# Deeper input prefetch in the normalise-and-route block: four group buffers, four-group loop turns, and expert weight loads moved between groups

A Trainium2 kernel in raw Bass, reviewed for correctness before it was run.

## The reference

~~~python
import numpy as np
import jax
import jax.numpy as jnp
def _softmax(x, axis=-1):
    return jax.nn.softmax(x, axis=axis)
def _gelu(x):
    return jax.nn.gelu(x, approximate=True)
def _silu(x):
    return jax.nn.silu(x)
def _sigmoid(x):
    return jax.nn.sigmoid(x)
def _layernorm(x, axis=-1, eps=1e-05):
    m = jnp.mean(x, axis=axis, keepdims=True)
    v = jnp.var(x, axis=axis, keepdims=True)
    return (x - m) / jnp.sqrt(v + eps)
def _scatter_add(tgt, idx, src, axis=0):
    return tgt.at[idx].add(src)
def _segment_sum(src, seg, n):
    return jax.ops.segment_sum(src, seg, n)
kernel_name = 'mk_recurrent_d1_jaxref_r4_35f635'
def setup_inputs(seed: int=0):
    np.random.seed(seed)
    _w = jnp.asarray
    def _L0_attn_setup():
        import jax, jax.numpy as jnp
        import numpy as np
        DIM = 256
        HID = int(DIM * 1.5)
        GHID = int(DIM * 2)
        K = 4
        ALPHA_LOG_SCALE = -8.0
        def _rmsnorm(x, gamma):
            n = jnp.linalg.norm(x, axis=-1, keepdims=True)
            return gamma * jnp.sqrt(jnp.asarray(x.shape[-1], x.dtype)) * (x / n)
        def _causal_depthwise_conv(x, w, b):
            xc = jnp.transpose(x, (0, 2, 1))
            xc = jnp.pad(xc, ((0, 0), (0, 0), (K - 1, 0)))
            y = jax.lax.conv_general_dilated(xc, w, window_strides=(1,), padding='VALID', dimension_numbers=('NCH', 'OIH', 'NCH'), feature_group_count=w.shape[0])
            y = y + b[None, :, None]
            return jnp.transpose(y, (0, 2, 1))
        def _linear_scan(alpha, x):
            def combine(c1, c2):
                a1, b1 = c1
                a2, b2 = c2
                return (a1 * a2, a2 * b1 + b2)
            _, h = jax.lax.associative_scan(combine, (alpha, x), axis=1)
            return h
        key = jax.random.key(seed)
        ks = jax.random.split(key, 8)
        N, T = (4, 512)
        x = jax.random.normal(ks[0], (N, T, DIM), jnp.float32)
        W_in = jax.random.normal(ks[1], (2 * HID, DIM), jnp.float32) * DIM ** (-0.5)
        conv_w = jax.random.normal(ks[2], (HID, 1, K), jnp.float32) * 0.25
        conv_b = jnp.zeros((HID,), jnp.float32)
        W_gates = jax.random.normal(ks[3], (2 * HID, HID), jnp.float32) * HID ** (-0.5)
        b_gates = jnp.zeros((2 * HID,), jnp.float32)
        forget_base = jnp.linspace(-4.323, -9.0, HID, dtype=jnp.float32)
        W_out = jax.random.normal(ks[4], (DIM, HID), jnp.float32) * HID ** (-0.5)
        W_grow = jax.random.normal(ks[5], (2 * GHID, DIM), jnp.float32) * DIM ** (-0.5)
        W_shrink = jax.random.normal(ks[6], (DIM, GHID), jnp.float32) * GHID ** (-0.5)
        gamma1 = jnp.ones((DIM,), jnp.float32)
        gamma2 = jnp.ones((DIM,), jnp.float32)
        return {'x': x, 'gamma1': gamma1, 'W_in': W_in, 'conv_w': conv_w, 'conv_b': conv_b, 'W_gates': W_gates, 'b_gates': b_gates, 'forget_base': forget_base, 'W_out': W_out, 'gamma2': gamma2, 'W_grow': W_grow, 'W_shrink': W_shrink}
    _L0_attn_in = _L0_attn_setup()
    def _L0_ffn_setup():
        import jax, jax.numpy as jnp
        import numpy as np
        B, T, D, E, H, K = (4, 512, 256, 8, 512, 2)
        key = jax.random.key(seed)
        k0, k1, k2, k3 = jax.random.split(key, 4)
        x = jax.random.normal(k0, (B, T, D), dtype=jnp.float32)
        router_w = jax.random.normal(k1, (E, D), dtype=jnp.float32) * D ** (-0.5)
        w1 = jax.random.normal(k2, (E, D, H), dtype=jnp.float32) * D ** (-0.5)
        w2 = jax.random.normal(k3, (E, H, D), dtype=jnp.float32) * H ** (-0.5)
        return {'x': x, 'router_w': router_w, 'w1': w1, 'w2': w2}
    _L0_ffn_in = _L0_ffn_setup()
    _d = {'L0_attn_x': _L0_attn_in['x'], 'L0_attn_gamma1': _L0_attn_in['gamma1'], 'L0_attn_W_in': _L0_attn_in['W_in'], 'L0_attn_conv_w': _L0_attn_in['conv_w'], 'L0_attn_conv_b': _L0_attn_in['conv_b'], 'L0_attn_W_gates': _L0_attn_in['W_gates'], 'L0_attn_b_gates': _L0_attn_in['b_gates'], 'L0_attn_forget_base': _L0_attn_in['forget_base'], 'L0_attn_W_out': _L0_attn_in['W_out'], 'L0_attn_gamma2': _L0_attn_in['gamma2'], 'L0_attn_W_grow': _L0_attn_in['W_grow'], 'L0_attn_W_shrink': _L0_attn_in['W_shrink'], 'L0_ffn_router_w': _L0_ffn_in['router_w'], 'L0_ffn_w1': _L0_ffn_in['w1'], 'L0_ffn_w2': _L0_ffn_in['w2']}
    _x0 = _d['L0_attn_x']
    _d['L0_attn_x'] = jax.random.normal(jax.random.fold_in(jax.random.key(seed), 1), (8, 1024, 256), dtype=_x0.dtype)
    del _x0
    return _d
def reference(L0_attn_x, L0_attn_gamma1, L0_attn_W_in, L0_attn_conv_w, L0_attn_conv_b, L0_attn_W_gates, L0_attn_b_gates, L0_attn_forget_base, L0_attn_W_out, L0_attn_gamma2, L0_attn_W_grow, L0_attn_W_shrink, L0_ffn_router_w, L0_ffn_w1, L0_ffn_w2):
    def _L0_attn_ref(x, gamma1, W_in, conv_w, conv_b, W_gates, b_gates, forget_base, W_out, gamma2, W_grow, W_shrink):
        import jax, jax.numpy as jnp
        import numpy as np
        DIM = 256
        HID = int(DIM * 1.5)
        GHID = int(DIM * 2)
        K = 4
        ALPHA_LOG_SCALE = -8.0
        def _rmsnorm(x, gamma):
            n = jnp.linalg.norm(x, axis=-1, keepdims=True)
            return gamma * jnp.sqrt(jnp.asarray(x.shape[-1], x.dtype)) * (x / n)
        def _causal_depthwise_conv(x, w, b):
            xc = jnp.transpose(x, (0, 2, 1))
            xc = jnp.pad(xc, ((0, 0), (0, 0), (K - 1, 0)))
            y = jax.lax.conv_general_dilated(xc, w, window_strides=(1,), padding='VALID', dimension_numbers=('NCH', 'OIH', 'NCH'), feature_group_count=w.shape[0])
            y = y + b[None, :, None]
            return jnp.transpose(y, (0, 2, 1))
        def _linear_scan(alpha, x):
            def combine(c1, c2):
                a1, b1 = c1
                a2, b2 = c2
                return (a1 * a2, a2 * b1 + b2)
            _, h = jax.lax.associative_scan(combine, (alpha, x), axis=1)
            return h
        xn = _rmsnorm(x, gamma1)
        u = jnp.einsum('btd,hd->bth', xn, W_in)
        gate, v = jnp.split(u, 2, axis=-1)
        v = _causal_depthwise_conv(v, conv_w, conv_b)
        g = jnp.einsum('bth,gh->btg', v, W_gates) + b_gates
        forget, inp = jnp.split(g, 2, axis=-1)
        log_alpha = ALPHA_LOG_SCALE * jax.nn.softplus(forget_base) * jax.nn.sigmoid(forget)
        alpha = jnp.exp(log_alpha)
        beta = jnp.sqrt(1.0 - alpha ** 2 + 1e-06)
        xg = beta * jax.nn.sigmoid(inp) * v
        h = _linear_scan(alpha, xg)
        hawk_out = jnp.einsum('bth,dh->btd', jax.nn.gelu(gate, approximate=False) * h, W_out)
        x = x + hawk_out
        xn2 = _rmsnorm(x, gamma2)
        grow = jnp.einsum('btd,gd->btg', xn2, W_grow)
        gate2, v2 = jnp.split(grow, 2, axis=-1)
        mlp = jnp.einsum('btg,dg->btd', jax.nn.gelu(gate2, approximate=False) * v2, W_shrink)
        return x + mlp
    def _L0_ffn_ref(x, router_w, w1, w2):
        import jax, jax.numpy as jnp
        import numpy as np
        B, T, D, E, H, K = (4, 512, 256, 8, 512, 2)
        Bb, Tt, Dd = x.shape
        N = Bb * Tt
        logits = jnp.einsum('btd,ed->bte', x, router_w)
        top_vals, top_idx = jax.lax.top_k(logits, K)
        top_w = jax.nn.softmax(top_vals, axis=-1)
        xf = x.reshape(N, Dd)
        h = jnp.einsum('nd,edh->enh', xf, w1)
        h = jnp.square(jax.nn.relu(h))
        y = jnp.einsum('enh,ehd->end', h, w2)
        idx_f = top_idx.reshape(N, K)
        w_f = top_w.reshape(N, K)
        y_sel = y[idx_f, jnp.arange(N)[:, None]]
        out = jnp.einsum('nk,nkd->nd', w_f, y_sel)
        return out.reshape(Bb, Tt, Dd)
    x = L0_attn_x
    xn = _layernorm(x, axis=-1)
    s = _L0_attn_ref(xn, L0_attn_gamma1, L0_attn_W_in, L0_attn_conv_w, L0_attn_conv_b, L0_attn_W_gates, L0_attn_b_gates, L0_attn_forget_base, L0_attn_W_out, L0_attn_gamma2, L0_attn_W_grow, L0_attn_W_shrink)
    g = _silu(_L0_ffn_ref(xn, L0_ffn_router_w, L0_ffn_w1, L0_ffn_w2))
    x = x + s * g
    return x
_drawn_inputs = setup_inputs
def setup_inputs(seed=0):
    import zlib
    import numpy as np
    out = dict(_drawn_inputs(seed))
    spreads = {'L0_attn_gamma1': (1.0, 0.2),
     'L0_attn_conv_b': (0.0, 0.1),
     'L0_attn_b_gates': (0.0, 0.535),
     'L0_attn_gamma2': (1.0, 0.2)}
    factors = {}
    for name, (base, spread) in spreads.items():
        noise = np.random.default_rng([zlib.crc32(name.encode()), seed]).standard_normal(out[name].shape)
        drawn = base * np.exp(spread * noise) if base else spread * noise
        out[name] = jnp.asarray(drawn.astype(out[name].dtype))
    for name, factor in factors.items():
        out[name] = (out[name] * factor).astype(out[name].dtype)
    return out
~~~

## The kernel before

This version passed the check below.

Parts that the change does not touch are left out, as marked.

~~~python
from contextlib import ExitStack
import concourse.bass as bass
from concourse import mybir
P = 128
F32 = mybir.dt.float32
F32R = mybir.dt.float32r
BF16 = mybir.dt.bfloat16
U32 = mybir.dt.uint32
I32 = mybir.dt.int32
ALU = mybir.AluOpType
ACT = mybir.ActivationFunctionType
AX_X = mybir.AxisListType.X
ds = bass.ds
LN_EPS = 1e-5
BETA_EPS = 1e-6
ALPHA_LOG_SCALE = -8.0
BIG = 3.0e38
GROUP = 4
RING = 8
class Chain:
    def __init__(self, eng, sem):
        self.eng, self.sem, self.n, self.base = eng, sem, 0, None
    def link(self, ins):
        ins.then_inc(self.sem, 1)
        self.n += 1
        self.eng.wait_ge(self.sem, self.n if self.base is None else self.base + self.n)
    def repeat(self, i, first, per_turn):
        self.base = (i - first) * per_turn
        self.mark = self.n
    def end_turn(self, turns, per_turn):
        assert self.n - self.mark == per_turn, (self.n - self.mark, per_turn)
        self.base = None
        self.n = self.mark + turns * per_turn
def normalise_and_route(nc, sb, t, x, router_w, w1, w2, xn_dram):
    N, D = x.shape
    E, _, H = w1.shape
    NT = N // P
    NG = NT // GROUP
    KD, KH = D // P, H // P
    GC = GROUP * P
    T = t["tiles"]
    WD = KD * H
    x_v = x.rearrange("(g q p) d -> g p q d", q=GROUP, p=P)
    xn_v = xn_dram.rearrange("(g q p) d -> g p q d", q=GROUP, p=P)
    w1_v = w1.rearrange("e (k p) h -> e p k h", p=P)
    w2_v = w2.rearrange("e (k p) d -> e p k d", p=P)
    with ExitStack() as ctx:
        def sem(name):
            return ctx.enter_context(nc.semaphore(name))
        def tile(name, shape, dt=F32):
            return ctx.enter_context(nc.sbuf_tensor(name, shape, dt))
        xa = tile("xa", [P, 2, GROUP, D])
        xn = tile("xn", [P, 2, GROUP, D])
        xT = tile("xT", [P, 2, KD, GC])
        stage1 = tile("stage1", [P, WD])
        stage2 = tile("stage2", [P, WD])
        bn6 = tile("bn6", [P, 2, GROUP, 6])
        mv = tile("mv", [P, 2, GROUP, 2])
        std = tile("std", [P, 2, GROUP])
        sv = tile("sv", [P, 2, GROUP])
        rstd = tile("rstd", [P, 2, GROUP])
        isv = tile("isv", [P, 2, GROUP])
        rrow = tile("rrow", [E, D])
        rT = tile("rT", [P, KD, E])
        eps = tile("eps", [P, 1])
# ... lines 66 to 88 left out
        a_i = tile("a_i", [P, 2, NT], I32)
        b_i = tile("b_i", [P, 2, NT], I32)
        a_f = tile("a_f", [P, 2, NT])
        b_f = tile("b_f", [P, 2, NT])
        ohb = tile("ohb", [P, 2, 2, P], BF16)
        oha = tile("oha", [P, 2, 2, 2, T], BF16)
        texp_f = tile("texp_f", [1, T])
        cmp_e = tile("cmp_e", [1, T, E])
        tokf = tile("tokf", [P, T])
        dexp = tile("dexp", [P, NT])
        den = tile("den", [P, NT])
        spare = tile("spare_1", [1, 1])
        x_in = [sem(f"x_in{j}") for j in range(2)]
        small_in = sem("small_in")
        w1_in, w2_in = sem("w1_in"), sem("w2_in")
        w_hi, w_lo = sem("w_hi"), sem("w_lo")
        pool_const, dve_const = sem("pool_const"), sem("dve_const")
        stats_ready, std_ready = sem("stats_ready"), sem("std_ready")
        xn_ready = sem("xn_ready")
        xn_stored = [sem(f"xn_stored{j}") for j in range(2)]
        xT_psum, xT_ready = sem("xT_psum"), sem("xT_ready")
        rT_psum, rT_ready = sem("rT_psum"), sem("rT_ready")
        lg_psum, logits_copied = sem("lg_psum"), sem("logits_copied")
        chosen_ready, prefix_psum = sem("chosen_ready"), sem("prefix_psum")
        score_gap, gap_exp = sem("score_gap"), sem("gap_exp")
        onehot_ready, onehot_used, perm_psum = sem("onehot_ready"), sem("onehot_used"), sem("perm_psum")
        dve_chain = sem("dve_chain_1")
        routed = sem("routed")
        xT_ps = ctx.enter_context(nc.psum_tensor("xT_ps", [P, 2, KD, GC], F32))
        lg_ps = ctx.enter_context(nc.psum_tensor("lg_ps", [P, 2, GC], F32))
        pf_ps = ctx.enter_context(nc.psum_tensor("pf_ps", [P, 2, NT * E], F32))
        ident = t["ident"]
        block = ctx.enter_context(nc.Block())
        TURNS = NG // 2
        @block.sync
        def _(sp):
            def group_of(view, g):
                return view[g] if isinstance(g, int) else view[ds(g, 1)].rearrange("o p q d -> (o p) q d")
            def expert_in(i):
                for src, dst, landed in ((w1_v, stage1, w1_in), (w2_v, stage2, w2_in)):
                    if not (isinstance(i, int) and i == 0):
                        sp.wait_ge(w_lo, 2 * i)
                    s = group_of(src, i)
                    sp.dma_start(dst[:].rearrange("p (k n) -> p k n", k=s.shape[1]), s).then_inc(landed, 16)
            def turn(i, last):
                for j in range(2):
                    g = 2 * i + j
                    sp.wait_ge(xn_ready, g + 1)
                    sp.dma_start(group_of(xn_v, g), xn[:, j]).then_inc(xn_stored[j], 16)
                    if not last:
                        sp.dma_start(xa[:, j], group_of(x_v, g + 2)).then_inc(x_in[j], 16)
            for j in range(2):
                sp.dma_start(xa[:, j], group_of(x_v, j)).then_inc(x_in[j], 16)
            sp.dma_start(rrow[:], router_w).then_inc(small_in, 16)
            expert_in(0)
            turn(0, False)
            with sp.Fori(1, TURNS - 1) as i:
                expert_in(i)
                turn(i, False)
            expert_in(E - 1)
            turn(TURNS - 1, True)
            for j in range(2):
                sp.wait_ge(xn_stored[j], 16 * TURNS)
        @block.gpsimd
        def _(pool):
            pool.iota(row_f[:], pattern=[[1, P]], base=0, channel_multiplier=0, allow_small_or_imprecise_dtypes=True)
            pool.iota(col_f[:], pattern=[[0, 1]], base=0, channel_multiplier=1, allow_small_or_imprecise_dtypes=True)
            pool.iota(iota_e[:], pattern=[[1, E]], base=-E, channel_multiplier=0, allow_small_or_imprecise_dtypes=True)
            pool.iota(iota_cap[:], pattern=[[P, NT]], base=0, channel_multiplier=0, allow_small_or_imprecise_dtypes=True)
            pool.iota(iota_a[:], pattern=[[1, T]], base=0, channel_multiplier=0, allow_small_or_imprecise_dtypes=True)
            pool.iota(iota_ab[:], pattern=[[1, T]], base=0, channel_multiplier=0, allow_small_or_imprecise_dtypes=True)
            pool.iota(iota_b[:], pattern=[[1, P]], base=0, channel_multiplier=0, allow_small_or_imprecise_dtypes=True)
            pool.iota(iota_t[:], pattern=[[1, NT]], base=0, channel_multiplier=0, allow_small_or_imprecise_dtypes=True)
            pool.memset(ones[:], 1.0)
            pool.memset(zeros_nt[:], 0.0)
            pool.memset(eps[:], LN_EPS).then_inc(pool_const, 1)
            def split_low(i, first):
                for n, (stage, landed) in enumerate(((stage1, w1_in), (stage2, w2_in))):
                    pool.wait_ge(w_hi, 2 * i + n + 1)
                    at = ds(i * 2 * WD + n * WD, WD)
                    pool.tensor_tensor(t["w_lo"][:, at], stage[:], t["w_hi"][:, at].bitcast(F32),
                                       ALU.subtract).then_inc(w_lo, 1)
            with pool.Fori(0, E) as i:
                split_low(i, False)
        @block.scalar
        def _(act):
            def deviations(g, j, first):
                act.wait_ge(stats_ready, g + 1)
                if not first:
                    act.wait_ge(xn_ready, g - 1)
                act.activation(std[:, j], mv[:, j, :, 1], ACT.Sqrt, bias=eps[:])
                act.activation(sv[:, j], mv[:, j, :, 1], ACT.Sqrt).then_inc(std_ready, 1)
            def turn(i, first, last):
                for j in range(2):
                    g = 2 * i + j
                    if not (last and j == 1):
                        deviations(g + 1, 1 - j, first and j == 0)
                    act.wait_ge(xT_psum, g + 1)
                    if not first:
                        act.wait_ge(lg_psum, g - 1)
                    for k in range(KD):
                        ev = act.activation(xT[:, j, k], xT_ps[:, j, k], ACT.Copy)
                    ev.then_inc(xT_ready, 1)
                    stage, landed = ((stage1, w1_in), (stage2, w2_in))[j]
                    act.wait_ge(landed, 16 * (i + 1))
                    act.activation(t["w_hi"][:, ds(i * 2 * WD + j * WD, WD)], stage[:], ACT.Copy).then_inc(w_hi, 1)
            act.wait_ge(pool_const, 1)
            deviations(0, 0, True)
            turn(0, True, False)
            with act.Fori(1, TURNS - 1) as i:
                turn(i, False, False)
            turn(TURNS - 1, False, True)
            act.wait_ge(score_gap, 1)
            act.activation(dexp[:], ix[:], ACT.Exp).then_inc(gap_exp, 1)
        @block.tensor
        def _(pe):
            pe.wait_ge(small_in, 16)
            pe.wait_ge(dve_const, 1)
            for k in range(KD):
                tr = pe.transpose(pf_ps[:, 0, k * E:(k + 1) * E], rrow[:, k * P:(k + 1) * P], ident[0:E, 0:E])
            tr.then_inc(rT_psum, 1)
            def transposes(g, j, first):
                pe.wait_ge(xn_ready, g + 1)
                if not first:
                    pe.wait_ge(xT_ready, g - 1)
                for k in range(KD):
                    for q in range(GROUP):
                        tr = pe.transpose(xT_ps[:, j, k, q * P:(q + 1) * P], xn[:, j, q, k * P:(k + 1) * P], ident[:])
                tr.then_inc(xT_psum, 1)
            def logits(g, j, copied):
                pe.wait_ge(xT_ready, g + 1)
                if copied is not None:
                    pe.wait_ge(logits_copied, copied)
                for q in range(GROUP):
                    for k in range(KD):
                        mm = pe.matmul(lg_ps[:, j, q * E:(q + 1) * E], xT[:, j, k, q * P:(q + 1) * P], rT[:, k],
                                       start=(k == 0), stop=(k == KD - 1))
                mm.then_inc(lg_psum, 1)
            def turn(i, first):
                transposes(2 * i, 0, False)
                logits(2 * i - 1, 1, None if first else 2 * i - 2)
                transposes(2 * i + 1, 1, False)
                logits(2 * i, 0, 2 * i - 1)
            transposes(0, 0, True)
            pe.wait_ge(rT_ready, 1)
            transposes(1, 1, True)
            logits(0, 0, None)
            turn(1, True)
            with pe.Fori(2, TURNS) as i:
                turn(i, False)
            logits(NG - 1, 1, NG - 2)
            pe.wait_ge(chosen_ready, 1)
            pe.matmul(pf_ps[:, 0], tri[:], chosen[:], start=True, stop=True)
            pe.matmul(pf_ps[:, 1], ones[:], chosen[:], start=True, stop=True).then_inc(prefix_psum, 1)
            perm = lg_ps[:, 0, 0:2 * T]
            def place(i, j, n, flags):
                pe.wait_ge(onehot_ready, 2 * i + j + 1)
                for c in range(2):
                    mm = pe.matmul(perm, ohb[:, j, c], oha[:, j, c].rearrange("p v a -> p (v a)"),
                                   start=flags[0] and c == 0, stop=flags[1] and c == 1)
                mm.then_inc(onehot_used, 1)
            place(0, 0, 0, (True, False))
            place(0, 1, 1, (False, False))
            with pe.Fori(1, NT // 2 - 1) as i:
                place(i, 0, 0, (False, False))
                place(i, 1, 0, (False, False))
            place(NT // 2 - 1, 0, 0, (False, False))
            place(NT // 2 - 1, 1, 0, (False, True))
        @block.vector
        def _(dve):
            ch = Chain(dve, dve_chain)
            dve.wait_ge(pool_const, 1)
            dve.tensor_scalar(ident[:], row_f[:], col_f[:], None, ALU.is_equal).then_inc(dve_const, 1)
            dve.tensor_scalar(tri[:], row_f[:], col_f[:], None, ALU.is_gt)
            def stats(g, i, j):
                dve.wait_ge(x_in[j], 16 * (i + 1))
                for q in range(GROUP):
                    ins = dve.bn_stats(bn6[:, j, q], xa[:, j, q])
                ch.link(ins)
                dve.memset(spare[:], 0.0)
                for q in range(GROUP):
                    ins = dve.bn_aggr(mv[:, j, q], bn6[:, j, q])
                ins.then_inc(stats_ready, 1)
            def finish(g, i, j, first):
                dve.wait_ge(std_ready, g + 1)
                dve.reciprocal(rstd[:, j], std[:, j])
                ch.link(dve.reciprocal(isv[:, j], sv[:, j]))
                dve.tensor_tensor(t["r1"][:, ds(g * GROUP, GROUP)], std[:, j], isv[:, j], ALU.mult)
                if not first:
                    dve.wait_ge(xn_stored[j], 16 * i)
                    dve.wait_ge(xT_psum, g - 1)
                for q in range(GROUP):
                    ins = dve.tensor_scalar(xn[:, j, q], xa[:, j, q], mv[:, j, q, 0:1], rstd[:, j, q:q + 1],
                                            ALU.subtract, ALU.mult)
                ins.then_inc(xn_ready, 1)
            def keep_logits(g, j):
                dve.wait_ge(lg_psum, g + 1)
                dve.tensor_copy(logit[:, ds(g * GROUP, GROUP)],
                                lg_ps[:, j, 0:GROUP * E].rearrange("p (q e) -> p q e", q=GROUP)).then_inc(logits_copied, 1)
            stats(0, 0, 0)
            stats(1, 0, 1)
            finish(0, 0, 0, True)
            dve.wait_ge(rT_psum, 1)
            dve.tensor_copy(rT[:], pf_ps[:, 0, 0:KD * E].rearrange("p (k e) -> p k e", k=KD)).then_inc(rT_ready, 1)
            def turn(i, first):
                stats(2 * i + 2, i + 1, 0)
                finish(2 * i + 1, i, 1, first)
                if not first:
                    keep_logits(2 * i - 1, 1)
                stats(2 * i + 3, i + 1, 1)
                finish(2 * i + 2, i + 1, 0, False)
                keep_logits(2 * i, 0)
            n0 = ch.n
            turn(0, True)
            per_turn = ch.n - n0
            with dve.Fori(1, TURNS - 1) as i:
                ch.repeat(i, 1, per_turn)
                turn(i, False)
            ch.end_turn(TURNS - 2, per_turn)
            finish(NG - 1, TURNS - 1, 1, False)
            keep_logits(NG - 3, 1)
            keep_logits(NG - 2, 0)
            keep_logits(NG - 1, 1)
            dve.wait_ge(logits_copied, NG)
            def spread_e(ap):
                return ap.unsqueeze(2).to_broadcast([P, NT, E])
            def spread_t(ap):
                return ap.unsqueeze(1).to_broadcast([P, NT, E])
            score = logit
            for n in range(2):
                ch.link(dve.tensor_reduce(best[n][:], score[:], AX_X, ALU.max))
                ch.link(dve.tensor_tensor(wk[0][:], score[:], spread_e(best[n][:]), ALU.is_equal))
                ch.link(dve.scalar_tensor_tensor(wk[1][:], wk[0][:], float(E), spread_t(iota_e[:]), ALU.mult, ALU.subtract))
# ... lines 322 to 354 left out
            ch.link(dve.tensor_copy(b_f[:], b_i[:]))
            def onehots(i, j, first):
                tt = 2 * i + j
                if not first:
                    dve.wait_ge(onehot_used, tt - 1)
                for c in range(2):
                    dve.tensor_scalar(ohb[:, j, c], iota_b[:], b_f[:, c, ds(tt, 1)], None, ALU.is_equal)
                    dve.tensor_scalar(oha[:, j, c, 0], iota_ab[:], a_f[:, c, ds(tt, 1)], col_f[:], ALU.is_equal, ALU.mult)
                    ins = dve.tensor_scalar(oha[:, j, c, 1], iota_ab[:], a_f[:, c, ds(tt, 1)], iota_t[:, ds(tt, 1)],
                                            ALU.is_equal, ALU.mult)
                ins.then_inc(onehot_ready, 1)
            onehots(0, 0, True)
            onehots(0, 1, True)
            with dve.Fori(1, NT // 2) as i:
                onehots(i, 0, False)
                onehots(i, 1, False)
            dve.wait_ge(gap_exp, 1)
            ch.link(dve.tensor_scalar(den[:], dexp[:], 1.0, None, ALU.add))
# ... lines 373 to 376 left out
            ch.link(dve.tensor_reduce(texp_f[:], cmp_e[:], AX_X, ALU.add))
            dve.tensor_scalar(t["tile_expert"][:], texp_f[:], float(E - 1), float(2 * WD), ALU.min, ALU.mult)
            dve.wait_ge(onehot_used, NT)
            ch.link(dve.tensor_copy(tokf[:], lg_ps[:, 0, T:2 * T]))
# ... lines 381 to 383 left out
def experts(nc, t, xn_dram, y_dram, raw_loads):
    T = t["tiles"]
    D = xn_dram.shape[1]
    KD = D // P
    H = t["H"]
    KH = H // P
    WD = KD * H
    E = t["E"]
    with ExitStack() as ctx:
        def sem(name):
            return ctx.enter_context(nc.semaphore(name))
        def tile(name, shape, dt=F32):
            return ctx.enter_context(nc.sbuf_tensor(name, shape, dt))
# ... lines 397 to 407 left out
        x_ps = ctx.enter_context(nc.psum_tensor("x_ps", [P, 2, 512], F32))
        h_ps = ctx.enter_context(nc.psum_tensor("h_ps", [P, 2, 512], F32))
        hT_ps = ctx.enter_context(nc.psum_tensor("hT_ps", [P, 2, 512], F32))
        y_ps = ctx.enter_context(nc.psum_tensor("y_ps", [P, 2, 512], F32))
# ... lines 412 to 417 left out
        y_stored = [sem(f"y_stored{n}") for n in range(RING)]
        ident, w_hi, w_lo = t["ident"], t["w_hi"], t["w_lo"]
        block = ctx.enter_context(nc.Block())
        TURNS = T // RING
        assert T % RING == 0
        @block.gpsimd
        def _(pool):
            def pick(a, n, i):
                if not (isinstance(i, int) and i == 0):
                    pool.wait_ge(gathered[n], 16 * i)
                pool.tensor_copy(idx[n][:], t["token_of_slot"][:, ds(a, 1)]).then_inc(idx_ready, 1)
            def gather(a, n, i):
                if not (isinstance(i, int) and i == 0):
                    pool.wait_ge(x_turned, a - RING + 1)
                pool.wait_ge(idx_ready, a + 1)
# ... lines 433 to 437 left out
            for n in range(RING):
                pick(n + 1, (n + 1) % RING, (n + 1) // RING)
                gather(n, n, 0)
            with pool.Fori(1, TURNS - 1) as i:
                for n in range(RING):
                    pick(RING * i + n + 1, (n + 1) % RING, i + (n + 1) // RING)
                    gather(RING * i + n, n, i)
            for n in range(RING):
                if n + 1 < RING:
                    pick(T - RING + n + 1, n + 1, TURNS - 1)
                gather(T - RING + n, n, TURNS - 1)
        @block.tensor
        def _(pe):
            def turn_x(a, n, i):
                pe.wait_ge(gathered[n % RING], 16 * (i + n // RING + 1))
                if not (isinstance(a, int) and a < 2):
                    pe.wait_ge(x_lo_ready, a - 1)
                for k in range(KD):
                    tr = pe.transpose(x_ps[:, n % 2, k * P:(k + 1) * P], xg[n % RING][:, k * P:(k + 1) * P], ident[:])
                tr.then_inc(x_turned, 1)
            def weights_of(a, count):
                _, starts = nc.values_load_multi_w_load_instructions(
                    t["tile_expert"][0:1, ds(a, count)], engines=[mybir.EngineType.PE],
                    min_val=0, max_val=(E - 1) * 2 * WD,
                    skip_runtime_bounds_check_because="block 1 caps the expert at E - 1")
                return starts
            def first_product(a, n, start):
                pe.wait_ge(x_lo_ready, a + 1)
                if not (isinstance(a, int) and a < 2):
                    pe.wait_ge(h2_ready, a - 1)
                for k in range(KD):
                    at = ds(start + k * H, H)
                    xs = slice(k * P, (k + 1) * P)
                    out = h_ps[:, n % 2, 0:H]
                    pe.matmul(out, x_hi[:, n % 2, xs], w_hi[:, at], start=(k == 0), stop=False)
                    pe.matmul(out, x_hi[:, n % 2, xs], w_lo[:, at], start=False, stop=False)
                    mm = pe.matmul(out, x_lo[:, n % 2, xs], w_hi[:, at], start=False, stop=(k == KD - 1))
                mm.then_inc(h_done, 1)
            def turn_h(a, n):
                pe.wait_ge(h2_ready, a + 1)
                if not (isinstance(a, int) and a < 1):
                    pe.wait_ge(h_lo_ready, 2 * a)
                for k in range(KH):
# ... lines 481 to 483 left out
            def second_product(a, n, start):
                if not (isinstance(a, int) and a < 2):
                    pe.wait_ge(y_copied, a - 1)
                for k in range(KH):
                    if k % (KH // 2) == 0:
                        pe.wait_ge(h_lo_ready, 2 * a + k // (KH // 2) + 1)
                    at = ds(start + WD + k * D, D)
                    hs = slice(k * P, (k + 1) * P)
                    out = y_ps[:, n % 2, 0:D]
                    pe.matmul(out, h_hi[:, n % 2, hs], w_hi[:, at], start=(k == 0), stop=False)
                    pe.matmul(out, h_hi[:, n % 2, hs], w_lo[:, at], start=False, stop=False)
                    mm = pe.matmul(out, h_lo[:, n % 2, hs], w_hi[:, at], start=False, stop=(k == KH - 1))
                mm.then_inc(y_done, 1)
            def step(a, n, i, starts):
                last = isinstance(a, int) and a + 1 >= T
                if not (isinstance(a, int) and a + 2 >= T):
                    turn_x(a + 2, n + 2, i)
                turn_h(a, n)
                if not last:
                    first_product(a + 1, n + 1, starts[n + 1])
                second_product(a, n, starts[n])
# ... lines 505 to 508 left out
            for n in range(RING):
                step(n, n, 0, starts)
            with pe.Fori(1, TURNS - 1) as i:
                starts = weights_of(RING * i, RING + 1)
                for n in range(RING):
                    step(RING * i + n, n, i, starts)
            starts = weights_of(T - RING, RING)
            for n in range(RING):
                step(T - RING + n, n, TURNS - 1, starts)
        @block.scalar
        def _(act):
            def high_x(a, n):
                act.wait_ge(x_turned, a + 1)
                if not (isinstance(a, int) and a < 2):
                    act.wait_ge(h_done, a - 1)
                act.activation(x_hi[:, n % 2], x_ps[:, n % 2, 0:D], ACT.Copy).then_inc(x_hi_ready, 1)
            def relu_h(a, n):
                act.wait_ge(h_done, a + 1)
# ... lines 527 to 529 left out
            def high_h(a, n):
# ... lines 531 to 533 left out
                for part, half in enumerate((slice(0, H // 2), slice(H // 2, H))):
                    act.activation(h_hi[:, n % 2, half], hT_ps[:, part, 0:H // 2], ACT.Copy).then_inc(h_hi_ready, 1)
            def step(a, n):
                if not (isinstance(a, int) and a + 2 >= T):
# ... lines 538 to 593 left out
        @block.sync
        def _(sp):
            for dst, src in raw_loads:
                sp.dma_start(dst, src).then_inc(raw_in, 16)
            def store(a, n):
                sp.wait_ge(y_copied, a + 1)
                sp.dma_start(y_dram[ds(a * P, P), :], y_sb[:, n]).then_inc(y_stored[n], 16)
            for n in range(RING):
                store(n, n)
# ... lines 603 to 605 left out
            for n in range(RING):
                sp.wait_ge(y_stored[n], 16 * TURNS)
            sp.wait_ge(raw_in, 16 * len(raw_loads))
def weight_plan(D, HID, GHID):
    plan, at = {}, 0
# ... lines 611 to 615 left out
def prepare_weights(nc, t):
    plan, total = t["plan"], t["plan_columns"]
    raw, w_hi, w_lo, ident = t["raw"], t["wa_hi"], t["wa_lo"], t["ident"]
    BANKS, PER = 4, 512 // P
# ... lines 620 to 627 left out
    with ExitStack() as ctx:
        w_ps = ctx.enter_context(nc.psum_tensor("w_ps", [P, BANKS, 512], F32))
        turned = ctx.enter_context(nc.semaphore("w_turned"))
        hi_done = ctx.enter_context(nc.semaphore("w_hi_done"))
        lo_done = ctx.enter_context(nc.semaphore("w_lo_done"))
        rate = ctx.enter_context(nc.semaphore("rate"))
        absf = ctx.enter_context(nc.sbuf_tensor("absf", [P, 3], F32))
        ex = ctx.enter_context(nc.sbuf_tensor("ex", [P, 3], F32))
        z = ctx.enter_context(nc.sbuf_tensor("z", [P, 3], F32))
        z2 = ctx.enter_context(nc.sbuf_tensor("z2", [P, 3], F32))
        poly = ctx.enter_context(nc.sbuf_tensor("poly", [P, 3], F32))
        chain = ctx.enter_context(nc.semaphore("dve_chain_2b"))
# ... lines 640 to 650 left out
        def _(act):
# ... lines 652 to 654 left out
            for n in range(batches):
                act.wait_ge(turned, n + 1)
                act.activation(w_hi[:, n * 512:(n + 1) * 512], w_ps[:, n % BANKS], ACT.Copy).then_inc(hi_done, 1)
        @block.vector
        def _(dve):
# ... lines 660 to 679 left out
def recurrent_and_mix(nc, t, x, xn_dram, y_dram, out, blocks_per_batch):
    N, D = x.shape
    B = GROUP * P
    NB = N // B
    plan = t["plan"]
    KD = D // P
    KV = plan["gates"][2]
    KG = plan["shrink"][2]
    HALO = 3
# ... lines 689 to 697 left out
    with ExitStack() as ctx:
        def sem(name):
            return ctx.enter_context(nc.semaphore(name))
        def tile(name, shape, dt=F32):
            return ctx.enter_context(nc.sbuf_tensor(name, shape, dt))
# ... lines 703 to 735 left out
        A_ps = ctx.enter_context(nc.psum_tensor("A_ps", [P, 4, 512], F32))
        T_ps = ctx.enter_context(nc.psum_tensor("T_ps", [P, KD, 512], F32))
        O_ps = ctx.enter_context(nc.psum_tensor("O_ps", [P, 2, 512], F32))
# ... lines 739 to 776 left out
        @block.sync
        def _(sp):
            def load_xn(b):
                if real(b):
                    room(sp, xr_ready, b)
                    sp.dma_start(xn_t[:], rows(xn_dram, b)).then_inc(xn_in, 16)
            def period(p, par):
                if real(p - 3):
                    room(sp, out_done, p - 3)
                    sp.dma_start(x_t[:], rows(x, p - 3)).then_inc(x_in, 16)
                load_xn(p + 1)
                if real(p - 1):
                    room(sp, out_mult, p - 2)
                    sp.dma_start(x2[:, 1 - par], rows(xn_dram, p - 1)).then_inc(x2_in[1 - par], 16)
                if real(p - 3):
                    sp.wait_ge(out_done, p - 2)
                    sp.dma_start(rows(out, p - 3), mix[:]).then_inc(out_stored, 16)
            load_xn(0)
            run(sp, period)
            sp.wait_ge(out_stored, 16 * NB)
        @block.tensor
        def _(pe):
            def product(out, lhs_hi, lhs_lo, rhs_hi, rhs_lo, first, last):
                pe.matmul(out, lhs_hi, rhs_hi, start=first, stop=False)
                pe.matmul(out, lhs_hi, rhs_lo, start=False, stop=False)
# ... lines 802 to 808 left out
            def tokens(name, q, a_hi, a_lo):
# ... lines 810 to 815 left out
                return mm
            def turn(src, done):
                for k in range(KD):
                    for q in range(GROUP):
# ... lines 820 to 861 left out
            def s4(b):
                if real(b):
                    pe.wait_ge(x2r_ready, b + 1)
                    pe.wait_ge(x_lo_ready, min(b + 3, NB) if isinstance(b, int) else b + 3)
                    turn(scaled, x2_turned)
            def s5(b):
# ... lines 868 to 884 left out
            def s6(b):
# ... lines 886 to 888 left out
                for q in range(GROUP):
                    if q % 2 == 0:
                        pe.wait_ge(hawk_added, min(2 * b + q // 2 + 3, 2 * NB) if isinstance(b, int) else 2 * b + q // 2 + 3)
                    mm = tokens("shrink", q, gv_hi, gv_lo)
                    if q % 2:
# ... lines 894 to 908 left out
        def _(act):
# ... lines 910 to 916 left out
            def copy_v(b):
                for c in range(KV if real(b) else 0):
                    act.wait_ge(in_done, 2 * KV * b + c + 1)
                    room(act, conv_done, KV * (b - 1) + c + 1)
                    act.activation(vraw[:, c, HALO:], A_ps[:, c % 4], ACT.Copy).then_inc(v_copied, 1)
            def gelu_gate(b, par):
                for c in range(KV):
# ... lines 924 to 926 left out
            def high_v(b, c):
                if real(b):
                    act.wait_ge(conv_done, KV * b + c + 1)
                    room(act, g_done, 2 * KV * b)
                    act.activation(v_hi[:, c], vc[:, c], ACT.Copy).then_inc(v_hi_ready, 1)
            def high_x2(b):
                act.wait_ge(x2_turned, b + 1)
# ... lines 934 to 942 left out
            def high_gv(b, c):
                if real(b):
                    act.wait_ge(gv_ready, KG * b + c + 1)
                    room(act, mlp_done, 2 * b)
                    act.activation(gv_hi[:, c], gv[:, c % 2], ACT.Copy).then_inc(gv_hi_ready, 1)
            def gates(b, ms):
                if not real(b):
# ... lines 950 to 959 left out
            def high_gh(b):
                if real(b):
                    for c in range(KV):
                        act.wait_ge(gh_ready, KV * b + c + 1)
                        room(act, hawk_done, 2 * b)
                        act.activation(gh_hi[:, c], beta_h[:, c], ACT.Copy).then_inc(gh_hi_ready, 1)
            def decay(b):
                for c in range(KV):
# ... lines 968 to 975 left out
            def period(p, par):
                def squares(b, bpar):
                    if real(b):
                        act.wait_ge(hawk_added, 2 * b + 2)
                        act.wait_ge(x_turned, min(b + 3, NB) if isinstance(b, int) else b + 3)
                        for q in range(GROUP):
                            ins = act.activation(scaled[:, q], x2[:, bpar, q], ACT.Square, accum_out=n2[:, q:q + 1])
# ... lines 983 to 1020 left out
        def _(dve):
# ... lines 1022 to 1081 left out
            def add_hawk(b, par):
                dve.wait_ge(x2_in[par], 16 * (b // 2 + 1) if isinstance(b, int) else (b - par) * 8 + 16)
                for n in range(2):
                    dve.wait_ge(hawk_done, 2 * b + n + 1)
# ... lines 1086 to 1162 left out
        def _(pool):
            def period(p, par):
# ... lines 1165 to 1170 left out
                if real(p - 3):
# ... lines 1172 to 1175 left out
                    pool.wait_ge(out_mult, e + 1)
                    pool.wait_ge(x_in, 16 * (e + 1))
                    pool.tensor_tensor(mix[:], mix[:], x_t[:], ALU.add).then_inc(out_done, 1)
                if real(p):
# ... lines 1180 to 1185 left out
                if real(b):
# ... lines 1187 to 1190 left out
                    for n in range(2):
                        room(pool, y_in[n], 16 * GROUP * b)
                    pool.tensor_copy(yidx[:], t["slots"][:, :, ds(GROUP * b, GROUP)]).then_inc(yidx_ready, 1)
                    pool.wait_ge(yidx_ready, b + 1)
                    pool.tensor_tensor(spare[:], minus_half[0:1, 0:1], minus_half[0:1, 0:1], ALU.add)
# ... lines 1196 to 1202 left out
def build(nc, x, gamma1, W_in, conv_w, conv_b, W_gates, b_gates, forget_base, W_out, gamma2, W_grow, W_shrink,
          router_w, w1, w2, out, xn_dram, y_dram):
    batches, S, D = x.shape
    N = batches * S
    E, _, H = w1.shape
    HID, GHID = W_out.shape[1], W_shrink.shape[1]
    T = 2 * N // P + E
    T = -(-T // RING) * RING
# ... lines 1211 to 1213 left out
    with ExitStack() as ctx:
        def keep(name, shape, dt=F32):
            return ctx.enter_context(nc.sbuf_tensor(name, shape, dt))
# ... lines 1217 to 1230 left out
        t["raw_in"] = ctx.enter_context(nc.semaphore("raw_in"))
        ctx.enter_context(nc.allow_non_contiguous_dma(reason="small vectors, one element a partition"))
        with ExitStack() as moe:
            WE = E * 2 * (D // P) * H
            t["w_hi"] = moe.enter_context(nc.sbuf_tensor("w_hi", [P, WE], F32R))
            t["w_lo"] = moe.enter_context(nc.sbuf_tensor("w_lo", [P, WE], F32R))
            normalise_and_route(nc, None, t, xf, router_w, w1, w2, xn_dram)
            t["raw"] = moe.enter_context(nc.sbuf_tensor("raw", [P, columns], F32))
# ... lines 1239 to 1252 left out
INPUTS = ["L0_attn_x", "L0_attn_gamma1", "L0_attn_W_in", "L0_attn_conv_w", "L0_attn_conv_b", "L0_attn_W_gates",
          "L0_attn_b_gates", "L0_attn_forget_base", "L0_attn_W_out", "L0_attn_gamma2", "L0_attn_W_grow",
          "L0_attn_W_shrink", "L0_ffn_router_w", "L0_ffn_w1", "L0_ffn_w2"]
def kernel(**inputs):
# ... lines 1257 to 1261 left out
    for name in INPUTS:
        a = np.ascontiguousarray(inputs[name])
        arrays[f"in_{name}"] = a
        args.append(nc.dram_tensor(f"in_{name}", a.shape, mybir.dt.from_np(a.dtype), kind="ExternalInput").ap())
# ... lines 1266 to 1268 left out
    out = nc.dram_tensor("out_0", (b, s, d), F32, kind="ExternalOutput").ap()
    xn_dram = nc.dram_tensor("xn_rows", (b * s, d), F32, kind="Internal").ap()
    y_dram = nc.dram_tensor("y_rows", (tiles * P, d), F32, kind="Internal").ap()
# ... lines 1272 to 1275 left out
~~~

## The change

The first block reads the token groups through four input buffers instead of two, so the load of group g + 4 is issued once group g is finished. The Sync, Scalar and Vector loops are re-cut into turns of four groups, while the normalised, transposed and statistics buffers stay at two slots chosen by group parity. On the Sync queue the next input load now goes ahead of the store. Each expert's weight load follows every second store, so that its wait for the staging buffers does not hold back the first input loads.

~~~diff
--- before.py
+++ after.py
@@ -37,8 +37,9 @@
     NT = N // P
     NG = NT // GROUP
     KD, KH = D // P, H // P
     GC = GROUP * P
+    AHEAD = 4
     T = t["tiles"]
     WD = KD * H
     x_v = x.rearrange("(g q p) d -> g p q d", q=GROUP, p=P)
     xn_v = xn_dram.rearrange("(g q p) d -> g p q d", q=GROUP, p=P)
@@ -48,9 +49,9 @@
         def sem(name):
             return ctx.enter_context(nc.semaphore(name))
         def tile(name, shape, dt=F32):
             return ctx.enter_context(nc.sbuf_tensor(name, shape, dt))
-        xa = tile("xa", [P, 2, GROUP, D])
+        xa = tile("xa", [P, AHEAD, GROUP, D])
         xn = tile("xn", [P, 2, GROUP, D])
         xT = tile("xT", [P, 2, KD, GC])
         stage1 = tile("stage1", [P, WD])
         stage2 = tile("stage2", [P, WD])
@@ -97,9 +98,9 @@
         tokf = tile("tokf", [P, T])
         dexp = tile("dexp", [P, NT])
         den = tile("den", [P, NT])
         spare = tile("spare_1", [1, 1])
-        x_in = [sem(f"x_in{j}") for j in range(2)]
+        x_in = [sem(f"x_in{j}") for j in range(AHEAD)]
         small_in = sem("small_in")
         w1_in, w2_in = sem("w1_in"), sem("w2_in")
         w_hi, w_lo = sem("w_hi"), sem("w_lo")
         pool_const, dve_const = sem("pool_const"), sem("dve_const")
@@ -118,38 +119,41 @@
         lg_ps = ctx.enter_context(nc.psum_tensor("lg_ps", [P, 2, GC], F32))
         pf_ps = ctx.enter_context(nc.psum_tensor("pf_ps", [P, 2, NT * E], F32))
         ident = t["ident"]
         block = ctx.enter_context(nc.Block())
-        TURNS = NG // 2
+        TURNS = NG // AHEAD
+        assert NG % AHEAD == 0 and 2 * E == NG
         @block.sync
         def _(sp):
             def group_of(view, g):
                 return view[g] if isinstance(g, int) else view[ds(g, 1)].rearrange("o p q d -> (o p) q d")
-            def expert_in(i):
+            def expert_in(e):
                 for src, dst, landed in ((w1_v, stage1, w1_in), (w2_v, stage2, w2_in)):
-                    if not (isinstance(i, int) and i == 0):
-                        sp.wait_ge(w_lo, 2 * i)
-                    s = group_of(src, i)
+                    if not (isinstance(e, int) and e == 0):
+                        sp.wait_ge(w_lo, 2 * e)
+                    s = group_of(src, e)
                     sp.dma_start(dst[:].rearrange("p (k n) -> p k n", k=s.shape[1]), s).then_inc(landed, 16)
             def turn(i, last):
-                for j in range(2):
-                    g = 2 * i + j
+                for j in range(AHEAD):
+                    g = AHEAD * i + j
                     sp.wait_ge(xn_ready, g + 1)
-                    sp.dma_start(group_of(xn_v, g), xn[:, j]).then_inc(xn_stored[j], 16)
                     if not last:
-                        sp.dma_start(xa[:, j], group_of(x_v, g + 2)).then_inc(x_in[j], 16)
-            for j in range(2):
+                        sp.dma_start(xa[:, j], group_of(x_v, g + AHEAD)).then_inc(x_in[j], 16)
+                    sp.dma_start(group_of(xn_v, g), xn[:, j % 2]).then_inc(xn_stored[j % 2], 16)
+                    if j % 2:
+                        if not (last and j == AHEAD - 1):
+                            expert_in((AHEAD * i + j) // 2 + 1 if isinstance(i, int) else (AHEAD // 2) * i + j // 2 + 1)
+            for j in range(AHEAD):
                 sp.dma_start(xa[:, j], group_of(x_v, j)).then_inc(x_in[j], 16)
-            sp.dma_start(rrow[:], router_w).then_inc(small_in, 16)
-            expert_in(0)
+                if j == 1:
+                    sp.dma_start(rrow[:], router_w).then_inc(small_in, 16)
+                    expert_in(0)
             turn(0, False)
             with sp.Fori(1, TURNS - 1) as i:
-                expert_in(i)
                 turn(i, False)
-            expert_in(E - 1)
             turn(TURNS - 1, True)
             for j in range(2):
-                sp.wait_ge(xn_stored[j], 16 * TURNS)
+                sp.wait_ge(xn_stored[j], 8 * NG)
         @block.gpsimd
         def _(pool):
             pool.iota(row_f[:], pattern=[[1, P]], base=0, channel_multiplier=0, allow_small_or_imprecise_dtypes=True)
             pool.iota(col_f[:], pattern=[[0, 1]], base=0, channel_multiplier=1, allow_small_or_imprecise_dtypes=True)
@@ -178,21 +182,22 @@
                     act.wait_ge(xn_ready, g - 1)
                 act.activation(std[:, j], mv[:, j, :, 1], ACT.Sqrt, bias=eps[:])
                 act.activation(sv[:, j], mv[:, j, :, 1], ACT.Sqrt).then_inc(std_ready, 1)
             def turn(i, first, last):
-                for j in range(2):
-                    g = 2 * i + j
-                    if not (last and j == 1):
-                        deviations(g + 1, 1 - j, first and j == 0)
+                for j in range(AHEAD):
+                    g = AHEAD * i + j
+                    if not (last and j == AHEAD - 1):
+                        deviations(g + 1, (j + 1) % 2, first and j == 0)
                     act.wait_ge(xT_psum, g + 1)
-                    if not first:
+                    if not (first and j < 2):
                         act.wait_ge(lg_psum, g - 1)
                     for k in range(KD):
-                        ev = act.activation(xT[:, j, k], xT_ps[:, j, k], ACT.Copy)
+                        ev = act.activation(xT[:, j % 2, k], xT_ps[:, j % 2, k], ACT.Copy)
                     ev.then_inc(xT_ready, 1)
-                    stage, landed = ((stage1, w1_in), (stage2, w2_in))[j]
-                    act.wait_ge(landed, 16 * (i + 1))
-                    act.activation(t["w_hi"][:, ds(i * 2 * WD + j * WD, WD)], stage[:], ACT.Copy).then_inc(w_hi, 1)
+                    e = AHEAD // 2 * i + j // 2
+                    stage, landed = ((stage1, w1_in), (stage2, w2_in))[j % 2]
+                    act.wait_ge(landed, 16 * (e + 1))
+                    act.activation(t["w_hi"][:, ds(e * 2 * WD + j % 2 * WD, WD)], stage[:], ACT.Copy).then_inc(w_hi, 1)
             act.wait_ge(pool_const, 1)
             deviations(0, 0, True)
             turn(0, True, False)
             with act.Fori(1, TURNS - 1) as i:
@@ -223,20 +228,20 @@
                     for k in range(KD):
                         mm = pe.matmul(lg_ps[:, j, q * E:(q + 1) * E], xT[:, j, k, q * P:(q + 1) * P], rT[:, k],
                                        start=(k == 0), stop=(k == KD - 1))
                 mm.then_inc(lg_psum, 1)
-            def turn(i, first):
+            def pair(i, first):
                 transposes(2 * i, 0, False)
                 logits(2 * i - 1, 1, None if first else 2 * i - 2)
                 transposes(2 * i + 1, 1, False)
                 logits(2 * i, 0, 2 * i - 1)
             transposes(0, 0, True)
             pe.wait_ge(rT_ready, 1)
             transposes(1, 1, True)
             logits(0, 0, None)
-            turn(1, True)
-            with pe.Fori(2, TURNS) as i:
-                turn(i, False)
+            pair(1, True)
+            with pe.Fori(2, NG // 2) as i:
+                pair(i, False)
             logits(NG - 1, 1, NG - 2)
             pe.wait_ge(chosen_ready, 1)
             pe.matmul(pf_ps[:, 0], tri[:], chosen[:], start=True, stop=True)
             pe.matmul(pf_ps[:, 1], ones[:], chosen[:], start=True, stop=True).then_inc(prefix_psum, 1)
@@ -259,27 +264,29 @@
             ch = Chain(dve, dve_chain)
             dve.wait_ge(pool_const, 1)
             dve.tensor_scalar(ident[:], row_f[:], col_f[:], None, ALU.is_equal).then_inc(dve_const, 1)
             dve.tensor_scalar(tri[:], row_f[:], col_f[:], None, ALU.is_gt)
-            def stats(g, i, j):
-                dve.wait_ge(x_in[j], 16 * (i + 1))
+            def stats(g, i, a):
+                dve.wait_ge(x_in[a], 16 * (i + 1))
+                j = a % 2
                 for q in range(GROUP):
-                    ins = dve.bn_stats(bn6[:, j, q], xa[:, j, q])
+                    ins = dve.bn_stats(bn6[:, j, q], xa[:, a, q])
                 ch.link(ins)
                 dve.memset(spare[:], 0.0)
                 for q in range(GROUP):
                     ins = dve.bn_aggr(mv[:, j, q], bn6[:, j, q])
                 ins.then_inc(stats_ready, 1)
-            def finish(g, i, j, first):
+            def finish(g, i, a, first):
+                j = a % 2
                 dve.wait_ge(std_ready, g + 1)
                 dve.reciprocal(rstd[:, j], std[:, j])
                 ch.link(dve.reciprocal(isv[:, j], sv[:, j]))
                 dve.tensor_tensor(t["r1"][:, ds(g * GROUP, GROUP)], std[:, j], isv[:, j], ALU.mult)
                 if not first:
-                    dve.wait_ge(xn_stored[j], 16 * i)
+                    dve.wait_ge(xn_stored[j], 16 * (AHEAD // 2 * i + a // 2))
                     dve.wait_ge(xT_psum, g - 1)
                 for q in range(GROUP):
-                    ins = dve.tensor_scalar(xn[:, j, q], xa[:, j, q], mv[:, j, q, 0:1], rstd[:, j, q:q + 1],
+                    ins = dve.tensor_scalar(xn[:, j, q], xa[:, a, q], mv[:, j, q, 0:1], rstd[:, j, q:q + 1],
                                             ALU.subtract, ALU.mult)
                 ins.then_inc(xn_ready, 1)
             def keep_logits(g, j):
                 dve.wait_ge(lg_psum, g + 1)
@@ -290,24 +297,27 @@
             finish(0, 0, 0, True)
             dve.wait_ge(rT_psum, 1)
             dve.tensor_copy(rT[:], pf_ps[:, 0, 0:KD * E].rearrange("p (k e) -> p k e", k=KD)).then_inc(rT_ready, 1)
             def turn(i, first):
-                stats(2 * i + 2, i + 1, 0)
-                finish(2 * i + 1, i, 1, first)
-                if not first:
-                    keep_logits(2 * i - 1, 1)
-                stats(2 * i + 3, i + 1, 1)
-                finish(2 * i + 2, i + 1, 0, False)
-                keep_logits(2 * i, 0)
+                for j in range(AHEAD):
+                    g = AHEAD * i + j
+                    ahead, wrap = (j + 2) % AHEAD, (j + 2) // AHEAD
+                    stats(g + 2, i + wrap, ahead)
+                    finish(g + 1, i + (j + 1) // AHEAD, (j + 1) % AHEAD, first and j == 0)
+                    if not (first and j == 0):
+                        keep_logits(g - 1, (j + 1) % 2)
             n0 = ch.n
             turn(0, True)
             per_turn = ch.n - n0
             with dve.Fori(1, TURNS - 1) as i:
                 ch.repeat(i, 1, per_turn)
                 turn(i, False)
             ch.end_turn(TURNS - 2, per_turn)
-            finish(NG - 1, TURNS - 1, 1, False)
-            keep_logits(NG - 3, 1)
+            for g in range(NG - AHEAD, NG - 1):
+                if g + 2 < NG:
+                    stats(g + 2, TURNS - 1, (g + 2) % AHEAD)
+                finish(g + 1, TURNS - 1, (g + 1) % AHEAD, False)
+                keep_logits(g - 1, (g + 1) % 2)
             keep_logits(NG - 2, 0)
             keep_logits(NG - 1, 1)
             dve.wait_ge(logits_copied, NG)
             def spread_e(ap):
~~~

## The check

The check is the build for the chip, then a run in the instruction-level simulator with its race detector on. The run must end, and the outputs must be finite and agree with the reference within bounds. The ways it can end:

A. it passes
B. a data race: two accesses to the same memory (SBUF, PSUM or DRAM) that nothing orders, a PSUM bank conflict among them
C. a semaphore race: a wait that different increments can meet, or an increment or clear that is not ordered with a wait and can change what the wait sees
D. deadlock or hang: instructions wait on each other for ever, whether the build finds the cycle, the simulator stops, or the run times out
E. NaN or inf turns up in an output or on the way
F. wrong values: finite, but they differ from the reference by more than the check allows
G. a read of memory that was never written or still holds another tile's data, or an access out of bounds
H. the build refuses the kernel: no space, an operand or instruction that the hardware rules do not allow, or a check of the builder such as low-precision accumulation
I. the chip stops the program with an error

## The review, before the run

The numbers are N = 8192, NT = 64, NG = 16, E = 8, WD = 1024 and TURNS = 4. Both `NG % AHEAD == 0` and `2 * E == NG` hold. Loops over `Fori(1, TURNS - 1)` run i = 1, 2, with turns 0 and 3 peeled.

**`xa` slots.** Sync loads groups 0–3, then g + 4 in turns 0–2, which makes 16 loads. The reload of `xa[:, j]` follows `sp.wait_ge(xn_ready, g + 1)`. That is the last Vector read of group g, since `stats(g)` and `finish(g)` both come earlier on that engine. Vector waits for `x_in[a]` at 16·(i+1), with g + 2 = 4(i + wrap) + ahead. Each `x_in` semaphore has one DMA in flight, because the reload is issued only after Vector has passed the previous wait.

**`xn` slots.** `finish` waits for `xn_stored[j]` at `16 * (AHEAD // 2 * i + a // 2)`, which is 16·(g//2). For g = 2 that is 16 (store 0), and for g = 15 it is 112 (store 13). The wait `xT_psum, g - 1` covers TensorE's read of group g-2. The closing wait `8 * NG` = 128 equals eight stores per parity.

**Vector order.** A turn runs `stats(g+2)`, `finish(g+1)`, `keep_logits(g-1)`, the old sequence unrolled over four groups. Turns 0–2 end at stats 13, finish 12, keep 10. The tail runs stats 14 / finish 13 / keep 11, stats 15 / finish 14 / keep 12, finish 15 / keep 13, then keeps 14 and 15. Nothing is skipped or doubled, and the parity `(j + 1) % 2` is that of g-1. `mv[:, j]` is rewritten by `stats(g+2)` after `finish(g)`, which itself waited for ScalarE through `std_ready`.

**Chain count.** Each turn links 4 × (stats + finish) = 8, in the peeled turn and in the loop alike. `end_turn(TURNS - 2, per_turn)` adds 16.

**Scalar.** `deviations(g + 1, (j + 1) % 2, ...)` waits for `xn_ready` before reusing `std`. The `xT` slot is guarded by `lg_psum, g - 1`, skipped only for groups 0 and 1. The expert is e = 2i + j//2; the column offset `e * 2 * WD + j % 2 * WD` parses as intended. `w_hi` rises in the order that Pool's `2 * i + n + 1` expects.

**Expert loads.** Expert 0 is loaded first, then 1, 2 / 3, 4 / 5, 6 / 7; the integer and register forms agree for j = 1 and 3. `w_lo >= 2 * e` orders both ScalarE's and Pool's reads before the overwrite. Loads never overlap on `w1_in` or `w2_in`.

**Deadlock.** This deserves the closest trace, since `expert_in` now stalls Sync in mid-turn. After store g (odd), Sync waits for `w_lo` = g+1, so ScalarE must finish group g. That needs:
- `stats(g+1)`, which precedes `finish(g)`, already observed;
- `xT_psum` g+1, which follows from `xn_ready` g+1;
- `lg_psum` g-1, which needs `keep_logits(g-4)`, `xT_ready` g-1 and, ahead of it on TensorE's queue, the transposes of group g-1;
- the weight load already issued for expert (g-1)/2.

None needs a later store or input load. `finish(g+2)` needs store g, issued before the stall. There is no cycle, including g = 13 in the last turn, where expert 7 is requested.

**TensorE.** `pair` over `Fori(2, NG // 2)` is the old range 2..7. PSUM tensors, banks and flags are unchanged.

**Bounds, dtypes and numerics.** The largest dynamic load index is 4·2 + 3 + 4 = 15. No arithmetic changes.

**Least trust: SBUF space.** `xa` grows from 8 to 16 KiB per partition. `w_hi` and `w_lo` take 128 KiB; `xa`, `xn`, `xT` and the stages take 40. The routing tiles, partly hidden, and the kept tensors come to perhaps 25–36. That gives about 193–204 KiB, against the roughly 208 KiB that the Trainium skill's SBUF page gives as usable. It should fit, but the omitted declarations leave this open.

Chances: A 85%, B 2%, C 2%, D 3%, E 0.5%, F 1%, G 0.5%, H 6%, I 0%.

Forecast: A

## The result

The version passed the check.

## Which parts matter

Each of these was run through the same check:

- the change without its part at lines 101 to 122 (from `x_in = [sem(f"x_in{j}") for j in range(2)]`) of the kernel before: was refused by the build ("IndexError: list index out of range /   line 1281, in kernel: build(nc, *args, out, xn_dram, y_dram) /   line 1246, in build: normalise_and_route(nc, None, t, xf, router_w, w1, w2, xn_dram)")
- the change without its part at lines 127 to 194 (from `def expert_in(i):`) of the kernel before: deadlocked ("DeadlockException: Deadlock detected! / simulate(): machine quiescent with 52 timeline(s) still parked — deadlock: /   core 0 I-10981: parked on SemWait { wait: SyncWait { sync_type: semaphore, id: 108, ant_name: Some("w_hi"), wait_mode: sem_ge_reg, wait_value: None, wait_reg: Some("Pool_tmp_150") }, receive_overhead_ns: 8 }")

## Why

The version passed, and the accesses the change moved are ordered as follows. The sizes are N = 8192, NG = 16, E = 8 and TURNS = 4. The orderings come from reading the code. The two partial runs settle less, as stated below.

**Input slots.** Sync reloads `xa[:, j]` only after `sp.wait_ge(xn_ready, g + 1)`. `finish(g)` raises that count after the last Vector read of group g. The reload fetches `g + AHEAD` and raises `x_in[j]`. Vector waits for `x_in[a]` at `16 * (i + 1)`, with `a` the group number modulo four and `i` its quotient by four. Each `x_in` semaphore therefore has one load in flight. This matters because the Trainium skill's page "DMA: Bandwidth & Descriptors" warns that two loads sharing a semaphore can satisfy a wait early.

**Output slots.** `xn` still has two slots, so its counts must run by parity and not by turn. `dve.wait_ge(xn_stored[j], 16 * (AHEAD // 2 * i + a // 2))` equals 16·(g//2). For g = 15 that is 112, which is seven odd stores, up to group 13. Had it stayed `16 * i`, g = 15 would have waited for 48 only, and `xn` could be rewritten under the store of group 13 (not run). The closing `8 * NG` = 128 matches eight stores per parity.

**Vector loop.** `stats(g + 2)`, `finish(g + 1)`, `keep_logits(g - 1)` covers each group once. The chain links are 3 before the turns, 8 in turn 0, 16 over the two loop trips and 5 in the tail. That makes 32, for 16 stats and 16 finishes. The `assert` in `end_turn` guards the count per turn.

**Expert loads on Sync.** After the store of an odd group g, Sync waits for `w_lo` = g + 1.
- ScalarE must finish group g. That needs `stats(g + 1)`, which Vector runs before `finish(g)`.
- It also needs transposes of group g and logits of group g − 2. Neither waits for a later Sync instruction.
- Experts 1 to 7 are each requested once. The `last` test stops an eighth request; without it the index would be 8, outside the eight experts (not run).

**Runs with a part left out.** Without lines 101 to 122, the build stopped with "IndexError: list index out of range". By reading, Sync's prologue reaches `x_in[2]` in a list of two. `TURNS` and the new assertion were left out in the same run, so it says nothing of them separately.

Without lines 127 to 194, Sync and ScalarE keep the old turns of two groups while Vector uses four slots. In code order:
- Vector runs `stats(0)`, `stats(1)`, `finish(0)`, the `rT` copy, then `stats(2, 0, 2)`, which waits for `x_in[2]`. `finish(1)` stands after it. The old Sync raises only `x_in[0]` and `x_in[1]`, so nothing ever meets that wait.
- Sync's first turn, at j = 1, waits for `xn_ready` 2, which `finish(1)` would raise.
- ScalarE's first turn raises `w_hi` once. Then `deviations(2, ...)` waits for `stats_ready` 3, raised only at the end of `stats(2)`. Its second `w_hi` increment stands later.
- Pool's first trip, second half, waits for `w_hi` 2.

Of the 52 parked timelines, the message as printed shows one, Pool on `w_hi`, with the value in a register. That is the far end of this chain; the root, `x_in[2]`, is by reading.

**Not settled.** No run tried another order of load, store and expert load within Sync's four-group turn; the second partial run restored the old order, but with the old two-group turns, and deadlocked. The build accepted the SBUF allocation, but no run shows how much room is left. No timing is shown.

## On a chip

No chip run and no timing is shown, so whether the deeper prefetch shortens the block, and how these loads and stores behave under real memory load, is open. The one-transfer-per-semaphore discipline that matters on hardware rests on the code together with the Trainium skill's page "DMA: Bandwidth & Descriptors".

## The review in hindsight

The forecast was right. The deciding step was the trace of the new mid-turn stall: "After store g (odd), Sync waits for `w_lo` = g+1, so ScalarE must finish group g". Each of ScalarE's needs was then followed back, and none led to a later store or input load.

The count "16·(g//2)" for `xn_stored` and the check that the tail neither skips nor doubles a group closed the other places where a re-cut loop usually slips.

The place it trusted least, SBUF space, was a fair doubt given that declarations are left out above. The build accepted the allocation, so that doubt did not come true.

The review checked the parts together. It did not single out how far Vector's `x_in[2]` and `x_in[3]` waits depend on Sync's new prologue, with which the deadlock of the second partial run agrees for `x_in[2]`; that is no error in the argument.

## What to carry to other kernels

When a buffer ring is deepened, change the semaphore list, the issuing engine and the consuming engine together, and check that every slot's wait has an increment. The run with Sync and ScalarE left at the old turns deadlocked. The wait a deadlock message prints may be only the far end of a chain, so follow each parked engine back to a semaphore that nobody raises or to a cycle of waits. Keep one transfer in flight per semaphore where a wait counts single transfers.
